# Constant setup on the Pool queue and its ordering, in a hand-synchronised gated cross-attention and expert block

A Trainium2 kernel in raw Bass, reviewed for correctness before it was run.

## The reference

~~~python
import numpy as np
import jax
import jax.numpy as jnp
def _softmax(x, axis=-1):
    return jax.nn.softmax(x, axis=axis)
def _gelu(x):
    return jax.nn.gelu(x, approximate=True)
def _silu(x):
    return jax.nn.silu(x)
def _sigmoid(x):
    return jax.nn.sigmoid(x)
def _layernorm(x, axis=-1, eps=1e-05):
    m = jnp.mean(x, axis=axis, keepdims=True)
    v = jnp.var(x, axis=axis, keepdims=True)
    return (x - m) / jnp.sqrt(v + eps)
def _scatter_add(tgt, idx, src, axis=0):
    return tgt.at[idx].add(src)
def _segment_sum(src, seg, n):
    return jax.ops.segment_sum(src, seg, n)
kernel_name = 'mk_flamingo_gated_d1_seqx_r4_d4fdd2'
def setup_inputs(seed: int=0):
    np.random.seed(seed)
    _w = jnp.asarray
    def _rec_inputs():
        import jax
        import jax.numpy as jnp
        _rk = jax.random.key(seed)
        x = 2.818e-05 + 1 * jax.random.normal(jax.random.fold_in(_rk, 1), (1, 2048, 256), jnp.float32)
        _lenS = 2048 - jax.random.randint(jax.random.fold_in(_rk, 7), (1,), 0, max(1, 2048 // 4) + 1, jnp.int32)
        _lenS2 = 1601 - jax.random.randint(jax.random.fold_in(_rk, 8), (1,), 0, max(1, 1601 // 4) + 1, jnp.int32)
        _ctx_1024P = jax.random.normal(jax.random.fold_in(_rk, 11), (1, 16, 256), jnp.float32)
        _ctx_1024c = jax.random.dirichlet(jax.random.fold_in(_rk, 511), 0.3 * jnp.ones((16,), jnp.float32), (1, 1601))
        _ctx_1024t = jnp.einsum('bsk,bkd->bsd', _ctx_1024c, _ctx_1024P)
        _ctx_1024t = _ctx_1024t * jax.lax.rsqrt(jnp.mean(jnp.square(_ctx_1024t)) + 1e-12) * 0.953939
        ctx_1024 = -0.000392918 + 0.999932 * (_ctx_1024t + 0.3 * jax.random.normal(jax.random.fold_in(_rk, 611), (1, 1601, 256), jnp.float32))
        _g = jax.random.normal(jax.random.fold_in(_rk, 9001), (2, 1), jnp.float32)
        _g = jnp.sign(_g) * jnp.maximum(jnp.abs(_g), 1.0) + (_g == 0) * 1.0
        g_xattn = _g[0]
        g_ffn = _g[1]
        return (x, ctx_1024, g_xattn, g_ffn)
    x, ctx_1024, g_xattn, g_ffn = _rec_inputs()
    def _L0_xattn_setup():
        import jax, jax.numpy as jnp
        import numpy as np
        key = jax.random.key(seed)
        k1, k2 = jax.random.split(key)
        B, S_ENC, S_DEC, D = (8, 512, 512, 256)
        enc_outputs = jax.random.normal(k1, (B, S_ENC, D), dtype=jnp.float32)
        dec_outputs = jax.random.normal(k2, (B, S_DEC, D), dtype=jnp.float32)
        return {'enc_outputs': enc_outputs, 'dec_outputs': dec_outputs}
    _L0_xattn_all = _L0_xattn_setup()
    _L0_xattn_in = {k: v for k, v in _L0_xattn_all.items() if k in ()}
    del _L0_xattn_all
    def _L0_ffn_setup():
        import jax, jax.numpy as jnp
        import numpy as np
        B, S, D, E, H, O = (4, 512, 256, 8, 512, 256)
        key = jax.random.key(seed)
        ks = jax.random.split(key, 8)
        sd = 1.0 / np.sqrt(D)
        sh = 1.0 / np.sqrt(H)
        return {'x': jax.random.normal(ks[0], (B, S, D), dtype=jnp.float32), 'gate_w': jax.random.uniform(ks[1], (D, E), jnp.float32, -sd, sd), 'gate_b': jax.random.uniform(ks[2], (E,), jnp.float32, -sd, sd), 'expert_w': jax.random.uniform(ks[3], (E, D, H), jnp.float32, -sd, sd), 'expert_b': jax.random.uniform(ks[4], (E, H), jnp.float32, -sd, sd), 'out_w': jax.random.uniform(ks[5], (H, O), jnp.float32, -sh, sh), 'out_b': jax.random.uniform(ks[6], (O,), jnp.float32, -sh, sh)}
    _L0_ffn_all = _L0_ffn_setup()
    _L0_ffn_in = {k: v for k, v in _L0_ffn_all.items() if k in ('gate_w', 'gate_b', 'expert_w', 'expert_b', 'out_w', 'out_b')}
    del _L0_ffn_all
    return {'x': x, 'ctx_1024': ctx_1024, 'g_xattn': g_xattn, 'g_ffn': g_ffn, 'L0_ffn_gate_w': _L0_ffn_in['gate_w'], 'L0_ffn_gate_b': _L0_ffn_in['gate_b'], 'L0_ffn_expert_w': _L0_ffn_in['expert_w'], 'L0_ffn_expert_b': _L0_ffn_in['expert_b'], 'L0_ffn_out_w': _L0_ffn_in['out_w'], 'L0_ffn_out_b': _L0_ffn_in['out_b']}
def reference(x, ctx_1024, g_xattn, g_ffn, L0_ffn_gate_w, L0_ffn_gate_b, L0_ffn_expert_w, L0_ffn_expert_b, L0_ffn_out_w, L0_ffn_out_b):
    import jax
    import jax.numpy as jnp
    def _L0_xattn_ref(enc_outputs, dec_outputs):
        import jax, jax.numpy as jnp
        import numpy as np
        a_t = jnp.einsum('bed,btd->bet', enc_outputs, dec_outputs)
        a_t = jax.nn.softmax(a_t, axis=-1)
        c_t = jnp.einsum('bet,bed->btd', a_t, enc_outputs)
        return c_t
    def _L0_ffn_ref(x, gate_w, gate_b, expert_w, expert_b, out_w, out_b):
        import jax, jax.numpy as jnp
        import numpy as np
        B, S, D, E, H, O = (4, 512, 256, 8, 512, 256)
        Bq, Sq, Dq = x.shape
        xt = x.reshape(-1, Dq)
        logits = xt @ gate_w + gate_b
        idx = jnp.argmax(logits, axis=-1)
        all_out = jnp.einsum('td,edh->teh', xt, expert_w) + expert_b[None]
        onehot = jax.nn.one_hot(idx, expert_w.shape[0], dtype=x.dtype)
        sel = jnp.einsum('te,teh->th', onehot, all_out)
        out = sel @ out_w + out_b
        return out.reshape(Bq, Sq, -1)
    x = x + jnp.tanh(g_xattn[0]) * _L0_xattn_ref(ctx_1024, _layernorm(x, axis=-1))
    x = x + jnp.tanh(g_ffn[0]) * _L0_ffn_ref(_layernorm(x, axis=-1), L0_ffn_gate_w, L0_ffn_gate_b, L0_ffn_expert_w, L0_ffn_expert_b, L0_ffn_out_w, L0_ffn_out_b)
    return x
_drawn_inputs = setup_inputs
def setup_inputs(seed=0):
    import zlib
    import numpy as np
    out = dict(_drawn_inputs(seed))
    spreads = {}
    factors = {'L0_ffn_expert_b': 6.845, 'L0_ffn_out_b': 5.484}
    for name, (base, spread) in spreads.items():
        noise = np.random.default_rng([zlib.crc32(name.encode()), seed]).standard_normal(out[name].shape)
        drawn = base * np.exp(spread * noise) if base else spread * noise
        out[name] = jnp.asarray(drawn.astype(out[name].dtype))
    for name, factor in factors.items():
        out[name] = (out[name] * factor).astype(out[name].dtype)
    return out
~~~

## The kernel before

This version failed with a data race:

~~~text
RaceCondition: Single-core race (core 0)
READ(ident) without proper synchronization with prior op WRITE(ident) which is Pool instruction #7, but this READ is only synchronized with Pool instructions through #5.
Prior Instruction I-102 :  PL TensorScalarAffineSelect out=[dt.float32@ident_set:[[128, 128], [1, 128]]] in=[R[Pool_val_1065353216_103], dt.float32@ident_set:[[128, 128], [1, 128]]] base=0 pattern=[[-1, 128]] channel_multiplier=1 compare_op=AluOpType.not_equal fill_value=nan  update:S[consts_ready]++1
Current Instruction I-117 :  PL TensorCopy out=[dt.float16@ident16_set:[[128, 128], [1, 128]]] in=[dt.float32@ident_set:[[128, 128], [1, 128]]]  update:S[consts_ready]++1
~~~

~~~python
from contextlib import ExitStack
import concourse.bass as bass
from concourse import mybir
ALU = mybir.AluOpType
ACT = mybir.ActivationFunctionType
F32 = mybir.dt.float32
F16 = mybir.dt.float16
AX_X = mybir.AxisListType.X
P = 128
BANK = 512
LN2 = 0.6931471805599453
PROB_SHIFT = 10 * LN2
CTX_SCALE = 2.0 ** 6
C_UNSCALE = 2.0 ** -16
W_SCALE = 2.0 ** 8
M_SCALE = 2.0 ** -8
OUT_UNSCALE = 2.0 ** -8
EPS = 1e-5
def bass_flamingo_gated_block(
    nc: bass.Bass,
    x: bass.AP,
    ctx_rows: bass.AP,
    g_xattn: bass.AP,
    g_ffn: bass.AP,
    gate_w: bass.AP,
    gate_b: bass.AP,
    expert_w: bass.AP,
    expert_b: bass.AP,
    out_w: bass.AP,
    out_b: bass.AP,
    out: bass.AP,
):
    _, T, D = x.shape
    S = ctx_rows.shape[1]
    NE, _, H = expert_w.shape
    O = out_w.shape[1]
    NT = T // P
    NS = -(-S // P)
    NF = S // P
    REST = S - NF * P
    KD = D // P
    KH = H // P
    NC = T // BANK
    NB = NE * O // BANK
    EPB = NE // NB
    WS = 3
    XG = 4
    NX = NT // XG
    assert KD == 2 and NC == 4 and NB == 4 and EPB == 2 and NS == NF + 1 and NS % 2 == 1 and D == O == 256
    def rows(j):
        return P if isinstance(j, int) is False or j < NF else REST
    with ExitStack() as stack:
        def sb(name, shape, dt):
            return stack.enter_context(nc.sbuf_tensor(name, shape, dt))
        def sem(name):
            return stack.enter_context(nc.semaphore(name))
        xt = sb("xt", [P, NT, D], F32)
        ctx = sb("ctx", [P, NS, D], F32)
        prob = sb("prob", [P, 2, T], F32)
        ynorm = prob[:, :, :].rearrange("p b (t d) -> p (b t) d", d=D)
        yT_hi = sb("yT_hi", [P, KD, T], F16)
        yT_lo = sb("yT_lo", [P, KD, T], F16)
        fold_hi, fold_lo = yT_hi, yT_lo
        cT_hi = sb("cT_hi", [P, NS, D], F16)
        cT_lo = sb("cT_lo", [P, NS, D], F16)
        ctxn_hi, ctxn_lo = cT_hi, cT_lo
        p_hi = sb("p_hi", [P, NS, T], F16)
        p_lo = sb("p_lo", [P, NS, T], F16)
        ew = sb("ew", [P, WS, KD, H], F32)
        ow_hi = sb("ow_hi", [P, KH, O], F16)
        ow_lo = sb("ow_lo", [P, KH, O], F16)
        area = sb("area", [P, KH * O], F32)
        ow = area[:, :].rearrange("p (c o) -> p c o", c=KH)
        wT = area[:, :].bitcast(F16).rearrange("p (b s c d) -> p b s c d", b=2, s=2, c=KH)
        y2 = area[:, 0:2 * D].rearrange("p (b d) -> p b d", b=2)
        y2T = area[:, 2 * D:4 * D].bitcast(F16).rearrange("p (b s k t) -> p b s k t", b=2, s=2, k=KD)
        eb = sb("eb", [64, H], F32)
        ebT_hi = sb("ebT_hi", [P, KH, 64], F16)
        ebT_lo = sb("ebT_lo", [P, KH, 64], F16)
        bias_f = sb("bias_f", [64, O], F32)
        ob = sb("ob", [64, O], F32)
        bias2 = sb("bias2", [64, O], F16)
        gw = sb("gw", [P, KD, NE], F32)
        gw_hi = sb("gw_hi", [P, KD, NE], F16)
        gw_lo = sb("gw_lo", [P, KD, NE], F16)
        gb = sb("gb", [P, NE], F32)
        gates = sb("gates", [P, 2], F32)
        tgates = sb("tgates", [P, 2], F32)
        gscale = sb("gscale", [P, 3], F32)
        ctxn = sb("ctxn", [P, D], F32)
        ident = sb("ident", [P, P], F32)
        ident16 = sb("ident16", [P, P], F16)
        desc = sb("desc", [P, NE], F32)
        held = sb("held", [P, 1], F32)
        eps = sb("eps", [P, 1], F32)
        stat6 = sb("stat6", [P, NT, 6], F32)
        stat2 = sb("stat2", [P, NT, 2], F32)
        sd = sb("sd", [P, NT], F32)
        rs = sb("rs", [P, NT], F32)
        nmr = sb("nmr", [P, NT], F32)
        smax = sb("smax", [P, NS], F32)
        nbias = sb("nbias", [P, NS], F32)
        zsum = sb("zsum", [P, NS], F32)
        rz = sb("rz", [P, NS], F32)
        bstat6 = sb("bstat6", [P, 2, 6], F32)
        bstat2 = sb("bstat2", [P, 2, 2], F32)
        bsd = sb("bsd", [P, 2], F32)
        brs = sb("brs", [P, 2], F32)
        bnmr = sb("bnmr", [P, 2], F32)
        lg = sb("lg", [P, NE], F32)
        lmax = sb("lmax", [P, 1], F32)
        wsel = sb("wsel", [P, NE], F32)
        wmax = sb("wmax", [P, 1], F32)
        mask = sb("mask", [P, NE], F32)
        onehot = sb("onehot", [P, P], F16)
        onehotT = sb("onehotT", [P, P], F16)
        ps = stack.enter_context(nc.psum_tensor("ps", [P, 8, BANK], F32))
        ps16 = ps[:, 7, 256:384].bitcast(F16)
        C_BANK, FFN_BANK, T_BANK, G_BANK = 0, 2, 6, 7
        logits_ps = ps[:, G_BANK, 0:NE]
        bias_ps = ps[:, G_BANK, 0:O]
        x_loaded = [sem(f"x_loaded{g}") for g in range(NX)]
        ctx_loaded = [sem(f"ctx_loaded{g}") for g in range(4)]
        small_loaded = sem("small_loaded")
        bias_loaded = sem("bias_loaded")
        ow_loaded = sem("ow_loaded")
        ew_loaded = [sem(f"ew_loaded{s}") for s in range(WS)]
        ew_used = sem("ew_used")
        out_stored = sem("out_stored")
        ident_zeroed = sem("ident_zeroed")
        consts_ready = sem("consts_ready")
        gate_zeroed = sem("gate_zeroed")
        stat6_done = sem("stat6_done")
        stat2_done = sem("stat2_done")
        sd_ready = sem("sd_ready")
        rs_done = sem("rs_done")
        nmr_done = sem("nmr_done")
        y_ready = sem("y_ready")
        tr_ready = sem("tr_ready")
        tr_hi_done = sem("tr_hi_done")
        tr_lo_done = sem("tr_lo_done")
        tanh_done = sem("tanh_done")
        gscale_ready = sem("gscale_ready")
        scores_ready = sem("scores_ready")
        smax_done = sem("smax_done")
        nbias_ready = sem("nbias_ready")
        exp_done = sem("exp_done")
        p_hi_ready = sem("p_hi_ready")
        p_lo_ready = sem("p_lo_ready")
        rz_ready = sem("rz_ready")
        ctxn_done = sem("ctxn_done")
        ctxn_hi_done = sem("ctxn_hi_done")
        ctxn_ready = sem("ctxn_ready")
        ow_scaled = sem("ow_scaled")
        ow_hi_done = sem("ow_hi_done")
        small_ready = sem("small_ready")
        ebT_ready = sem("ebT_ready")
        ebT_hi_done = sem("ebT_hi_done")
        ebT_lo_done = sem("ebT_lo_done")
        bias_acc = sem("bias_acc")
        bias_step = sem("bias_step")
        wT_ready = sem("wT_ready")
        wT_hi_done = sem("wT_hi_done")
        wT_lo_done = sem("wT_lo_done")
        fold_ready = sem("fold_ready")
        fold_hi_done = sem("fold_hi_done")
        fold_lo_done = sem("fold_lo_done")
        c_ready = sem("c_ready")
        x1_done = sem("x1_done")
        b6_done = sem("b6_done")
        b2_done = sem("b2_done")
        bsd_ready = sem("bsd_ready")
        brs_done = sem("brs_done")
        bnmr_ready = sem("bnmr_ready")
        y2_ready = sem("y2_ready")
        y2T_ready = sem("y2T_ready")
        y2T_hi_done = sem("y2T_hi_done")
        y2T_lo_done = sem("y2T_lo_done")
        logits_ready = sem("logits_ready")
        lg_done = sem("lg_done")
        lmax_done = sem("lmax_done")
        wsel_done = sem("wsel_done")
        wmax_done = sem("wmax_done")
        mask_done = sem("mask_done")
        onehot_ready = sem("onehot_ready")
        onehotT_ready = sem("onehotT_ready")
        onehotT_done = sem("onehotT_done")
        bias_ready = sem("bias_ready")
        bank_ready = sem("bank_ready")
        acc_done = sem("acc_done")
        x_view = x.rearrange("a (p i) d -> p (a i) d", i=NT)
        out_view = out.rearrange("a (p i) d -> p (a i) d", i=NT)
        ctx_full = ctx_rows[:, 0:NF * P, :].rearrange("a (p j) d -> p (a j) d", j=NF)
        ctx_rest = ctx_rows[0, NF * P:S, :]
        CG = NF // 3
        NCG = (NS + 1) // 2
        order = [("c", 0)]
        for c in range(NC):
            order += [("x", 2 * c), ("x", 2 * c + 1), ("c", c + 1)]
            if c:
                order.append(("s", c - 1))
        order += [("s", NC - 1)] + [("c", g) for g in range(NC + 1, NCG)]
        groups = [g for g in order if g[0] != "s"]
        NG = len(groups)
        TR_RING = 4
        def group_io(n):
            kind, g = groups[n]
            bank = ps[:, 4 + n % TR_RING, :]
            if kind == "x":
                src = bank.rearrange("p (k c) -> p k c", k=KD)
                return src, [t[:, :, 2 * g * P:2 * (g + 1) * P] for t in (yT_hi, yT_lo)]
            if g < NCG - 1:
                src = bank.rearrange("p (j c) -> p j c", j=2)
                return src, [t[:, 2 * g:2 * g + 2, :] for t in (cT_hi, cT_lo)]
            src = bank[:, 0:D].rearrange("p (k c) -> p k c", k=KD)[:, :, 0:REST]
            return src, [t[:, NS - 1, :].rearrange("p (k c) -> p k c", k=KD)[:, :, 0:REST] for t in (cT_hi, cT_lo)]
        block = stack.enter_context(nc.Block())
        @block.sync
        def _(sp):
            for g in range(NX):
                sp.dma_start(xt[:, XG * g:XG * (g + 1), :], x_view[:, XG * g:XG * (g + 1), :]).then_inc(x_loaded[g], 16)
            sp.dma_start(gates[:, 0:1], g_xattn.rearrange("(a b) -> a b", a=1).broadcast_to([P, 1])).then_inc(small_loaded, 16)
            sp.dma_start(gates[:, 1:2], g_ffn.rearrange("(a b) -> a b", a=1).broadcast_to([P, 1])).then_inc(small_loaded, 16)
            sp.dma_start(gw[:, :, :], gate_w.rearrange("(k p) e -> p k e", p=P)).then_inc(small_loaded, 16)
            sp.dma_start(gb[:, :], gate_b.rearrange("(a e) -> a e", a=1).broadcast_to([P, NE])).then_inc(small_loaded, 16)
            sp.dma_start(ow, out_w.rearrange("(c p) o -> p c o", p=P)).then_inc(ow_loaded, 16)
            sp.dma_start(ob[:, :], out_b.rearrange("(a o) -> a o", a=1).broadcast_to([64, O])).then_inc(bias_loaded, 16)
            sp.wait_ge(gate_zeroed, 1)
            sp.dma_start(eb[0:NE, :], expert_b).then_inc(bias_loaded, 16)
            sp.dma_start(eb[32:32 + NE, :], expert_b).then_inc(bias_loaded, 16)
            for e in range(NE):
                if e >= WS:
                    sp.wait_ge(ew_used, KD * (e - WS + 1))
                sp.dma_start(ew[:, e % WS, :, :], expert_w[e].rearrange("(k p) h -> p k h", p=P)).then_inc(ew_loaded[e % WS], 16)
            with sp.Fori(0, NT) as i:
                sp.wait_ge(acc_done, (NE + 1) * i + (NE + 1))
                sp.dma_start(out_view[:, bass.ds(i, 1), :], xt[:, bass.ds(i, 1), :]).then_inc(out_stored, 16)
            sp.wait_ge(out_stored, 16 * NT)
        @block.gpsimd
        def _(pool):
            nc.gpsimd.memset(ident[:, :], 0.0).then_inc(ident_zeroed, 1)
            pool.wait_ge(ident_zeroed, 1)
            nc.gpsimd.affine_select(out=ident[:, :], in_=ident[:, :], compare_op=ALU.not_equal, fill=1.0,
                                    base=0, pattern=[[-1, P]], channel_multiplier=1).then_inc(consts_ready, 1)
            nc.gpsimd.memset(eps[:, :], EPS).then_inc(consts_ready, 1)
            nc.gpsimd.memset(eb[:, :], 0.0).then_inc(gate_zeroed, 1)
            nc.gpsimd.memset(bias2[:, :], 0.0).then_inc(consts_ready, 1)
            nc.gpsimd.memset(onehot[:, :], 0.0).then_inc(consts_ready, 1)
            for e in range(NE):
                nc.gpsimd.memset(desc[:, e:e + 1], float(NE - e)).then_inc(consts_ready, 1)
            nc.gpsimd.tensor_copy(ident16[:, :], ident[:, :]).then_inc(consts_ready, 1)
            pool.wait_ge(small_loaded, 64)
            nc.gpsimd.tensor_scalar(gw[:, :, :], gw[:, :, :], W_SCALE, None, ALU.mult).then_inc(ow_scaled, 1)
            nc.gpsimd.tensor_scalar(gb[:, :], gb[:, :], W_SCALE, None, ALU.mult).then_inc(small_ready, 1)
            pool.wait_ge(ow_loaded, 16)
            nc.gpsimd.tensor_scalar(ow, ow, W_SCALE, None, ALU.mult).then_inc(ow_scaled, 1)
            pool.wait_ge(ow_scaled, 2)
            nc.gpsimd.tensor_copy(gw_hi[:, :, :], gw[:, :, :]).then_inc(ow_hi_done, 1)
            nc.gpsimd.tensor_copy(ow_hi[:, :, :], ow).then_inc(ow_hi_done, 1)
            pool.wait_ge(ow_hi_done, 2)
            nc.gpsimd.tensor_tensor(gw_lo[:, :, :], gw[:, :, :], gw_hi[:, :, :], ALU.subtract).then_inc(small_ready, 1)
            nc.gpsimd.tensor_tensor(ow_lo[:, :, :], ow, ow_hi[:, :, :], ALU.subtract).then_inc(small_ready, 1)
            def normalise_context(j, r):
                hi = ctxn_hi[0:r, bass.ds(j, 1), :].rearrange("p a d -> p (a d)")
                lo = ctxn_lo[0:r, bass.ds(j, 1), :].rearrange("p a d -> p (a d)")
                pool.wait_ge(ctxn_done, j + 1)
                nc.gpsimd.tensor_copy(hi, ctxn[0:r, :]).then_inc(ctxn_hi_done, 1)
                pool.wait_ge(ctxn_hi_done, j + 1)
                nc.gpsimd.tensor_tensor(lo, ctxn[0:r, :], hi, ALU.subtract).then_inc(ctxn_ready, 1)
            with pool.Fori(0, NF) as j:
                normalise_context(j, P)
            normalise_context(NF, REST)
        @block.scalar
        def _(act):
            for g in range(3):
                act.dma_start(ctx[:, CG * g:CG * (g + 1), :], ctx_full[:, CG * g:CG * (g + 1), :]).then_inc(ctx_loaded[g], 16)
            act.dma_start(ctx[0:REST, NF, :], ctx_rest).then_inc(ctx_loaded[3], 16)
            act.wait_ge(consts_ready, 2)
            def root(g):
                act.wait_ge(stat2_done, XG * (g + 1))
                nc.scalar.activation(sd[:, XG * g:XG * (g + 1)], stat2[:, XG * g:XG * (g + 1), 1], ACT.Sqrt,
                                     bias=eps[:, 0:1]).then_inc(sd_ready, 1)
            root(0)
            nx = 0
            for n, (kind, g) in enumerate(groups):
                src, (hi, _) = group_io(n)
                act.wait_ge(tr_ready, n + 1)
                nc.scalar.activation(hi, src, ACT.Copy).then_inc(tr_hi_done, 1)
                if kind == "c" and 0 <= g < NX - 1:
                    root(g + 1)
            act.wait_ge(small_loaded, 64)
            nc.scalar.activation(tgates[:, :], gates[:, :], ACT.Tanh).then_inc(tanh_done, 1)
            def softmax(j, b, r, first=False):
                act.wait_ge(nbias_ready, j + 1)
                if not first:
                    act.wait_ge(p_lo_ready, j - 1)
                nc.scalar.activation(prob[0:r, b, :], ps[0:r, 4 * b:4 * b + 4, :].rearrange("p a c -> p (a c)"), ACT.Exp,
                                     bias=nbias[0:r, bass.ds(j, 1)], accum_out=zsum[0:r, bass.ds(j, 1)]).then_inc(exp_done, 1)
                act.wait_ge(exp_done, j + 1)
                nc.scalar.activation(p_hi[0:r, bass.ds(j, 1), :].rearrange("p a t -> p (a t)"), prob[0:r, b, :],
                                     ACT.Copy).then_inc(p_hi_ready, 1)
            softmax(0, 0, P, first=True)
            softmax(1, 1, P, first=True)
            with act.Fori(1, NF // 2) as h:
                j = 2 * h
                softmax(j, 0, P)
                softmax(j + 1, 1, P)
            softmax(NF, 0, REST)
            act.wait_ge(ebT_ready, 1)
            nc.scalar.activation(ebT_hi[:, :, :], ps[:, 6, 0:KH * 64].rearrange("p (c e) -> p c e", c=KH), ACT.Copy,
                                 scale=W_SCALE).then_inc(ebT_hi_done, 1)
            def weight_hi(n, b):
                act.wait_ge(wT_ready, n + 1)
                if not (isinstance(n, int) and n < 2):
                    act.wait_ge(fold_ready, n - 1)
                nc.scalar.activation(wT[:, b, 0, :, :], ps[:, 4 + b, :].rearrange("p (c d) -> p c d", c=KH), ACT.Copy,
                                     scale=W_SCALE).then_inc(wT_hi_done, 1)
            def fold_hi_copy(n, b, e, k):
                act.wait_ge(fold_ready, n + 1)
                nc.scalar.activation(fold_hi[:, k, bass.ds(e * O, O)], ps[:, 6 + b, 0:O], ACT.Copy,
                                     scale=gscale[:, 1:2]).then_inc(fold_hi_done, 1)
            weight_hi(0, 0)
            weight_hi(1, 1)
            fold_hi_copy(0, 0, 0, 0)
            with act.Fori(1, NE) as e:
                weight_hi(2 * e, 0)
                fold_hi_copy(2 * e - 1, 1, e - 1, 1)
                weight_hi(2 * e + 1, 1)
                fold_hi_copy(2 * e, 0, e, 0)
            fold_hi_copy(2 * NE - 1, 1, NE - 1, 1)
            def onehot_out(i):
                act.wait_ge(onehotT_ready, i + 1)
                nc.scalar.activation(onehotT[:, :], ps16[:, 0:P], ACT.Copy).then_inc(onehotT_done, 1)
            def y2T_out(i, b):
                act.wait_ge(y2T_ready, i + 1)
                if not (isinstance(i, int) and i < 2):
                    act.wait_ge(bank_ready, NB * (i - 1))
                nc.scalar.activation(y2T[:, b, 0, :, :], ps[:, T_BANK, 0:D].rearrange("p (k t) -> p k t", k=KD),
                                     ACT.Copy).then_inc(y2T_hi_done, 1)
            def norm2(i, b):
                act.wait_ge(b2_done, i + 1)
                nc.scalar.activation(bsd[:, b:b + 1], bstat2[:, b, 1:2], ACT.Sqrt, bias=eps[:, 0:1]).then_inc(bsd_ready, 1)
                act.wait_ge(bnmr_ready, i + 1)
                if not (isinstance(i, int) and i < 2):
                    act.wait_ge(y2T_ready, i - 1)
                nc.scalar.activation(y2[:, b, :], xt[:, bass.ds(i, 1), :].rearrange("p a d -> p (a d)"), ACT.Identity,
                                     bias=bnmr[:, b:b + 1], scale=brs[:, b:b + 1]).then_inc(y2_ready, 1)
            act.wait_ge(fold_ready, 2 * NE)
            norm2(0, 0)
            y2T_out(0, 0)
            norm2(1, 1)
            with act.Fori(1, NT // 2) as h:
                s = 2 * h
                for u in range(2):
                    onehot_out(s + u - 2)
                    y2T_out(s + u - 1, 1 - u)
                    norm2(s + u, u)
            onehot_out(NT - 2)
            y2T_out(NT - 1, 1)
            onehot_out(NT - 1)
        @block.vector
        def _(dve):
            def statistics(g):
                dve.wait_ge(x_loaded[g], 16)
                for i in range(XG * g, XG * (g + 1)):
                    nc.vector.bn_stats(stat6[:, i, :], xt[:, i, :]).then_inc(stat6_done, 1)
                dve.wait_ge(stat6_done, XG * (g + 1))
                for i in range(XG * g, XG * (g + 1)):
                    nc.vector.bn_aggr(stat2[:, i, :], stat6[:, i, :]).then_inc(stat2_done, 1)
            def normalise(g):
                w = slice(XG * g, XG * (g + 1))
                dve.wait_ge(sd_ready, g + 1)
                nc.vector.reciprocal(rs[:, w], sd[:, w]).then_inc(rs_done, 1)
                dve.wait_ge(rs_done, g + 1)
                nc.vector.scalar_tensor_tensor(out=nmr[:, w], in0=stat2[:, w, 0], scalar=-1.0, in1=rs[:, w],
                                               op0=ALU.mult, op1=ALU.mult).then_inc(nmr_done, 1)
                dve.wait_ge(nmr_done, g + 1)
                for i in range(XG * g, XG * (g + 1)):
                    nc.vector.tensor_scalar(ynorm[:, i, :], xt[:, i, :], rs[:, i:i + 1], nmr[:, i:i + 1],
                                            ALU.mult, ALU.add).then_inc(y_ready, 1)
            statistics(0)
            normalise(0)
            for n, (kind, g) in enumerate(groups):
                if kind == "c" and g < NX - 1:
                    statistics(g + 1)
                src, (hi, lo) = group_io(n)
                dve.wait_ge(tr_hi_done, n + 1)
                nc.vector.tensor_tensor(lo, src, hi, ALU.subtract).then_inc(tr_lo_done, 1)
                if kind == "c" and g < NX - 1:
                    normalise(g + 1)
            dve.wait_ge(tanh_done, 1)
            for n, (col, scale) in enumerate(((0, CTX_SCALE), (1, M_SCALE), (1, W_SCALE))):
                nc.vector.tensor_scalar(gscale[:, n:n + 1], tgates[:, col:col + 1], scale, None, ALU.mult).then_inc(gscale_ready, 1)
            def row_max(j, b, r):
                dve.wait_ge(scores_ready, j + 1)
                c = bass.ds(j, 1)
                nc.vector.tensor_reduce(smax[0:r, c], ps[0:r, 4 * b:4 * b + 4, :].rearrange("p a c -> p (a c)"), AX_X,
                                        ALU.max).then_inc(smax_done, 1)
                dve.wait_ge(smax_done, j + 1)
                nc.vector.tensor_scalar(nbias[0:r, c], smax[0:r, c], -1.0, PROB_SHIFT, ALU.mult, ALU.add).then_inc(nbias_ready, 1)
            def split_prob(j, b, r):
                c = bass.ds(j, 1)
                dve.wait_ge(exp_done, j + 1)
                nc.vector.reciprocal(rz[0:r, c], zsum[0:r, c]).then_inc(rz_ready, 1)
                dve.wait_ge(rz_ready, j + 1)
                if not (isinstance(j, int) and j < 1):
                    dve.wait_ge(ctxn_ready, j)
                nc.vector.tensor_scalar(ctxn[0:r, :], ctx[0:r, c, :].rearrange("p a d -> p (a d)"), rz[0:r, c],
                                        gscale[0:r, 0:1], ALU.mult, ALU.mult).then_inc(ctxn_done, 1)
                dve.wait_ge(p_hi_ready, j + 1)
                nc.vector.tensor_tensor(p_lo[0:r, c, :].rearrange("p a t -> p (a t)"), prob[0:r, b, :],
                                        p_hi[0:r, c, :].rearrange("p a t -> p (a t)"), ALU.subtract).then_inc(p_lo_ready, 1)
            row_max(0, 0, P)
            row_max(1, 1, P)
            split_prob(0, 0, P)
            with dve.Fori(1, NF // 2) as h:
                j = 2 * h
                row_max(j, 0, P)
                split_prob(j - 1, 1, P)
                row_max(j + 1, 1, P)
                split_prob(j, 0, P)
            row_max(NF, 0, REST)
            split_prob(NF - 1, 1, P)
            split_prob(NF, 0, REST)
            dve.wait_ge(ebT_hi_done, 1)
            nc.vector.scalar_tensor_tensor(out=ebT_lo[:, :, :], in0=ps[:, 6, 0:KH * 64].rearrange("p (c e) -> p c e", c=KH),
                                           scalar=W_SCALE, in1=ebT_hi[:, :, :], op0=ALU.mult,
                                           op1=ALU.subtract).then_inc(ebT_lo_done, 1)
            def weight_lo(n, b):
                dve.wait_ge(wT_hi_done, n + 1)
                nc.vector.scalar_tensor_tensor(out=wT[:, b, 1, :, :], in0=ps[:, 4 + b, :].rearrange("p (c d) -> p c d", c=KH),
                                               scalar=W_SCALE, in1=wT[:, b, 0, :, :], op0=ALU.mult,
                                               op1=ALU.subtract).then_inc(wT_lo_done, 1)
            def fold_lo_part(n, b, e, k):
                dve.wait_ge(fold_hi_done, n + 1)
                w = bass.ds(e * O, O)
                nc.vector.scalar_tensor_tensor(out=fold_lo[:, k, w], in0=ps[:, 6 + b, 0:O], scalar=gscale[:, 1:2],
                                               in1=fold_hi[:, k, w], op0=ALU.mult, op1=ALU.subtract).then_inc(fold_lo_done, 1)
            weight_lo(0, 0)
            dve.wait_ge(bias_acc, 1)
            dve.wait_ge(bias_loaded, 48)
            nc.vector.scalar_tensor_tensor(out=bias_f[:, :], in0=ps[0:64, 7, 0:O], scalar=C_UNSCALE, in1=ob[:, :],
                                           op0=ALU.mult, op1=ALU.add).then_inc(bias_step, 1)
            dve.wait_ge(bias_step, 1)
            nc.vector.tensor_scalar(bias_f[:, :], bias_f[:, :], gscale[0:64, 2:3], None, ALU.mult).then_inc(bias_step, 1)
            dve.wait_ge(bias_step, 2)
            dve.wait_ge(consts_ready, 3)
            nc.vector.tensor_copy(bias2[0:NE, :], bias_f[0:NE, :]).then_inc(bias_step, 1)
            nc.vector.tensor_copy(bias2[32:32 + NE, :], bias_f[32:32 + NE, :]).then_inc(bias_step, 1)
            dve.wait_ge(bias_step, 4)
            nc.vector.tensor_tensor(bias2[32:32 + NE, :], bias_f[32:32 + NE, :], bias2[32:32 + NE, :],
                                    ALU.subtract).then_inc(bias_step, 1)
            weight_lo(1, 1)
            fold_lo_part(0, 0, 0, 0)
            with dve.Fori(1, NE) as e:
                weight_lo(2 * e, 0)
                fold_lo_part(2 * e - 1, 1, e - 1, 1)
                weight_lo(2 * e + 1, 1)
                fold_lo_part(2 * e, 0, e, 0)
            fold_lo_part(2 * NE - 1, 1, NE - 1, 1)
            def xtile(i):
                return xt[:, bass.ds(i, 1), :].rearrange("p a d -> p (a d)")
            def choose(i):
                dve.wait_ge(logits_ready, i + 1)
                nc.vector.tensor_tensor(lg[:, :], logits_ps, gb[:, :], ALU.add).then_inc(lg_done, 1)
                dve.wait_ge(lg_done, i + 1)
                nc.vector.tensor_reduce(lmax[:, :], lg[:, :], AX_X, ALU.max).then_inc(lmax_done, 1)
                dve.wait_ge(lmax_done, i + 1)
                nc.vector.scalar_tensor_tensor(out=wsel[:, :], in0=lg[:, :], scalar=lmax[:, 0:1], in1=desc[:, :],
                                               op0=ALU.is_equal, op1=ALU.mult).then_inc(wsel_done, 1)
                dve.wait_ge(wsel_done, i + 1)
                nc.vector.tensor_reduce(wmax[:, :], wsel[:, :], AX_X, ALU.max).then_inc(wmax_done, 1)
                dve.wait_ge(wmax_done, i + 1)
                if not (isinstance(i, int) and i < 1):
                    dve.wait_ge(onehotT_ready, i)
                for h in range(2):
                    ins = nc.vector.tensor_scalar(onehot[:, 32 * h:32 * h + NE], wsel[:, :], wmax[:, 0:1], None, ALU.is_equal)
                ins.then_inc(onehot_ready, 1)
                nc.vector.tensor_scalar(mask[:, :], wsel[:, :], wmax[:, 0:1], OUT_UNSCALE, ALU.is_equal,
                                        ALU.mult).then_inc(mask_done, 1)
            def residual(i, b):
                dve.wait_ge(c_ready, i + 1)
                nc.vector.scalar_tensor_tensor(out=xtile(i), in0=ps[:, C_BANK + b, 0:D], scalar=C_UNSCALE, in1=xtile(i),
                                               op0=ALU.mult, op1=ALU.add).then_inc(x1_done, 1)
                dve.wait_ge(x1_done, i + 1)
                nc.vector.memset(held[:, :], 0.0)
                nc.vector.bn_stats(bstat6[:, b, :], xtile(i)).then_inc(b6_done, 1)
                dve.wait_ge(b6_done, i + 1)
                nc.vector.memset(held[:, :], 0.0)
                nc.vector.bn_aggr(bstat2[:, b, :], bstat6[:, b, :]).then_inc(b2_done, 1)
                dve.wait_ge(bsd_ready, i + 1)
                nc.vector.reciprocal(brs[:, b:b + 1], bsd[:, b:b + 1]).then_inc(brs_done, 1)
                dve.wait_ge(brs_done, i + 1)
                nc.vector.scalar_tensor_tensor(out=bnmr[:, b:b + 1], in0=bstat2[:, b, 0:1], scalar=-1.0,
                                               in1=brs[:, b:b + 1], op0=ALU.mult, op1=ALU.mult).then_inc(bnmr_ready, 1)
            def y2T_low(i, b):
                dve.wait_ge(y2T_hi_done, i + 1)
                nc.vector.tensor_tensor(y2T[:, b, 1, :, :], ps[:, T_BANK, 0:D].rearrange("p (k t) -> p k t", k=KD),
                                        y2T[:, b, 0, :, :], ALU.subtract).then_inc(y2T_lo_done, 1)
            def combine(i):
                dve.wait_ge(bias_ready, i + 1)
                dve.wait_ge(y2_ready, i + 1)
                nc.vector.scalar_tensor_tensor(out=xtile(i), in0=bias_ps, scalar=OUT_UNSCALE, in1=xtile(i),
                                               op0=ALU.mult, op1=ALU.add).then_inc(acc_done, 1)
                dve.wait_ge(mask_done, i + 1)
                for e in range(NE):
                    if e % EPB == 0:
                        dve.wait_ge(bank_ready, NB * i + e // EPB + 1)
                    dve.wait_ge(acc_done, (NE + 1) * i + e + 1)
                    nc.vector.scalar_tensor_tensor(out=xtile(i), in0=ps[:, FFN_BANK + e // EPB, (e % EPB) * O:(e % EPB + 1) * O],
                                                   scalar=mask[:, e:e + 1], in1=xtile(i),
                                                   op0=ALU.mult, op1=ALU.add).then_inc(acc_done, 1)
            dve.wait_ge(small_ready, 3)
            dve.wait_ge(consts_ready, 13)
            residual(0, 0)
            y2T_low(0, 0)
            residual(1, 1)
            with dve.Fori(1, NT // 2) as h:
                s = 2 * h
                for u in range(2):
                    choose(s + u - 2)
                    y2T_low(s + u - 1, 1 - u)
                    residual(s + u, u)
                    combine(s + u - 2)
            choose(NT - 2)
            y2T_low(NT - 1, 1)
            combine(NT - 2)
            choose(NT - 1)
            combine(NT - 1)
        @block.tensor
        def _(pe):
            def transposes(n):
                kind, g = groups[n]
                bank = ps[:, 4 + n % TR_RING, :]
                if n >= TR_RING:
                    pe.wait_ge(tr_hi_done, n - TR_RING + 1)
                    pe.wait_ge(tr_lo_done, n - TR_RING + 1)
                if kind == "x":
                    pe.wait_ge(y_ready, 2 * g + 2)
                    for k in range(KD):
                        for h in range(2):
                            ins = nc.tensor.transpose(bank[:, (2 * k + h) * P:(2 * k + h + 1) * P],
                                                      ynorm[:, 2 * g + h, k * P:(k + 1) * P], ident[:, :])
                else:
                    last = g == NCG - 1
                    pe.wait_ge(ctx_loaded[3 if last else (2 * g + 1) // CG], 16)
                    pe.wait_ge(ctx_loaded[3 if last else 2 * g // CG], 16)
                    r = REST if last else P
                    for h in range(1 if last else 2):
                        for k in range(KD):
                            c = (2 * h + k) * P
                            ins = nc.tensor.transpose(bank[:, c:c + r], ctx[0:r, 2 * g + h, k * P:(k + 1) * P], ident[0:r, 0:r])
                ins.then_inc(tr_ready, 1)
            def score_products(j, b, r, chunks):
                for k in range(KD):
                    for part, others in ((cT_hi, (yT_hi, yT_lo)), (cT_lo, (yT_hi,))):
                        w = part[:, bass.ds(j, 1), :].rearrange("p a d -> p (a d)")[:, k * P:k * P + r]
                        for other in others:
                            for c in chunks:
                                first = k == 0 and part is cT_hi and other is yT_hi
                                last = k == KD - 1 and part is cT_lo
                                ins = nc.tensor.matmul(ps[0:r, 4 * b + c, :], w, other[:, k, c * BANK:(c + 1) * BANK],
                                                       start=first, stop=last)
                return ins
            def scores(j, b, r):
                if not (isinstance(j, int) and j < 2):
                    pe.wait_ge(exp_done, j - 1)
                score_products(j, b, r, range(NC)).then_inc(scores_ready, 1)
            pe.wait_ge(consts_ready, 1)
            n = 0
            for kind, g in order:
                if kind != "s":
                    transposes(n)
                    n += 1
                    continue
                need = groups.index(("x", 2 * g + 1)) + 1
                pe.wait_ge(tr_hi_done, need)
                pe.wait_ge(tr_lo_done, need)
                ins = score_products(0, 0, P, [g])
                if g == NC - 1:
                    ins.then_inc(scores_ready, 1)
            pe.wait_ge(tr_hi_done, NG)
            pe.wait_ge(tr_lo_done, NG)
            scores(1, 1, P)
            with pe.Fori(1, NF // 2) as h:
                j = 2 * h
                scores(j, 0, P)
                scores(j + 1, 1, P)
            scores(NF, 0, REST)
            pe.wait_ge(exp_done, NF)
            pe.wait_ge(bias_loaded, 48)
            for c in range(KH):
                ins = nc.tensor.transpose(ps[:, 6, 64 * c:64 * (c + 1)], eb[:, c * P:(c + 1) * P], ident[0:64, 0:64])
            ins.then_inc(ebT_ready, 1)
            def weight_transposes(n, b, slot, k):
                if not (isinstance(n, int) and n < 2):
                    pe.wait_ge(wT_lo_done, n - 1)
                for c in range(KH):
                    ins = nc.tensor.transpose(ps[:, 4 + b, c * P:(c + 1) * P], ew[:, slot, k, c * P:(c + 1) * P], ident[:, :])
                ins.then_inc(wT_ready, 1)
                return ins
            def fold_products(n, b):
                pe.wait_ge(wT_hi_done, n + 1)
                pe.wait_ge(wT_lo_done, n + 1)
                if not (isinstance(n, int) and n < 2):
                    pe.wait_ge(fold_lo_done, n - 1)
                m = 0
                for c in range(KH):
                    for part, other in ((0, ow_hi), (0, ow_lo), (1, ow_hi)):
                        ins = nc.tensor.matmul(ps[:, 6 + b, 0:O], wT[:, b, part, c, :], other[:, c, :],
                                               start=m == 0, stop=m == 3 * KH - 1)
                        m += 1
                ins.then_inc(fold_ready, 1)
            pe.wait_ge(small_ready, 3)
            pe.wait_ge(ew_loaded[0], 16)
            weight_transposes(0, 0, 0, 0)
            pe.wait_ge(ebT_lo_done, 1)
            m = 0
            for c in range(KH):
                for part, other in ((ebT_hi, ow_hi), (ebT_hi, ow_lo), (ebT_lo, ow_hi)):
                    ins = nc.tensor.matmul(ps[0:64, 7, 0:O], part[:, c, :], other[:, c, :],
                                           start=m == 0, stop=m == 3 * KH - 1)
                    m += 1
            ins.then_inc(bias_acc, 1)
            weight_transposes(1, 1, 0, 1)
            fold_products(0, 0)
            for e in range(1, NE):
                pe.wait_ge(ew_loaded[e % WS], 16 * (e // WS + 1))
                weight_transposes(2 * e, 0, e % WS, 0)
                if e == 1:
                    pe.wait_ge(bias_step, 1)
                fold_products(2 * e - 1, 1)
                weight_transposes(2 * e + 1, 1, e % WS, 1)
                fold_products(2 * e, 0)
            fold_products(2 * NE - 1, 1)
            def attend(i, b):
                if not (isinstance(i, int) and i < 2):
                    pe.wait_ge(x1_done, i - 1)
                m = 0
                for j in range(NS):
                    r = P if j < NF else REST
                    for left, right in ((p_hi, ctxn_hi), (p_hi, ctxn_lo), (p_lo, ctxn_hi)):
                        ins = nc.tensor.matmul(ps[:, C_BANK + b, 0:D], left[0:r, j, bass.ds(i * P, P)], right[0:r, j, :],
                                               start=m == 0, stop=m == 3 * NS - 1)
                        m += 1
                ins.then_inc(c_ready, 1)
            def y2_transposes(i, b):
                pe.wait_ge(y2_ready, i + 1)
                if not (isinstance(i, int) and i < 1):
                    pe.wait_ge(y2T_lo_done, i)
                for k in range(KD):
                    ins = nc.tensor.transpose(ps[:, T_BANK, k * P:(k + 1) * P], y2[:, b, k * P:(k + 1) * P], ident[:, :])
                ins.then_inc(y2T_ready, 1)
            def logits(i, b):
                pe.wait_ge(y2T_hi_done, i + 1)
                pe.wait_ge(y2T_lo_done, i + 1)
                if not (isinstance(i, int) and i < 1):
                    pe.wait_ge(acc_done, (NE + 1) * (i - 1) + 1)
                m = 0
                for k in range(KD):
                    for part, other in ((0, gw_hi), (0, gw_lo), (1, gw_hi)):
                        ins = nc.tensor.matmul(logits_ps, y2T[:, b, part, k, :], other[:, k, :], start=m == 0, stop=m == 3 * KD - 1)
                        m += 1
                ins.then_inc(logits_ready, 1)
            def onehot_transpose(i):
                pe.wait_ge(onehot_ready, i + 1)
                nc.tensor.transpose(ps16[:, 0:P], onehot[:, :], ident16[:, :]).then_inc(onehotT_ready, 1)
            def bias_product(i):
                pe.wait_ge(onehotT_done, i + 1)
                nc.tensor.matmul(bias_ps, onehotT[0:64, :], bias2[:, :], start=True, stop=True).then_inc(bias_ready, 1)
            def experts(i, b):
                for q in range(NB):
                    if not (isinstance(i, int) and i < 1):
                        pe.wait_ge(acc_done, (NE + 1) * (i - 1) + EPB * (q + 1) + 1)
                    m = 0
                    for k in range(KD):
                        for part, other in ((0, fold_hi), (0, fold_lo), (1, fold_hi)):
                            ins = nc.tensor.matmul(ps[:, FFN_BANK + q, :], y2T[:, b, part, k, :], other[:, k, q * BANK:(q + 1) * BANK],
                                                   start=m == 0, stop=m == 3 * KD - 1)
                            m += 1
                    ins.then_inc(bank_ready, 1)
                    if q == 0:
                        bias_product(i)
            pe.wait_ge(exp_done, NS)
            pe.wait_ge(p_lo_ready, NS)
            pe.wait_ge(p_hi_ready, NS)
            pe.wait_ge(ctxn_ready, NS)
            attend(0, 0)
            pe.wait_ge(fold_hi_done, 2 * NE)
            pe.wait_ge(fold_lo_done, 2 * NE)
            pe.wait_ge(bias_step, 5)
            attend(1, 1)
            y2_transposes(0, 0)
            logits(0, 0)
            def steps(s):
                for u in range(2):
                    attend(s + u, u)
                    onehot_transpose(s + u - 2)
                    y2_transposes(s + u - 1, 1 - u)
                    experts(s + u - 2, u)
                    logits(s + u - 1, 1 - u)
            steps(2)
            with pe.Fori(2, NT // 2) as h:
                steps(2 * h)
            onehot_transpose(NT - 2)
            y2_transposes(NT - 1, 1)
            experts(NT - 2, 0)
            logits(NT - 1, 1)
            onehot_transpose(NT - 1)
            experts(NT - 1, 1)
_INS = ['x', 'ctx_1024', 'g_xattn', 'g_ffn', 'L0_ffn_gate_w', 'L0_ffn_gate_b', 'L0_ffn_expert_w', 'L0_ffn_expert_b',
        'L0_ffn_out_w', 'L0_ffn_out_b']
_OUTS = [((1, 2048, 256), 'float32')]
def kernel(**inputs):
    import numpy as _np
    import concourse.bacc as _bacc
    from concourse import mybir as _mybir
    from concourse.bass_utils import run_bass_kernel_spmd as _run
    nc = _bacc.Bacc("TRN2", target_bir_lowering=False, num_devices=1)
    arrays, args = {}, []
    for name in _INS:
        a = _np.ascontiguousarray(inputs[name])
        arrays[f"in_{name}_dram"] = a
        args.append(nc.dram_tensor(f"in_{name}_dram", a.shape, _mybir.dt.from_np(a.dtype), kind="ExternalInput").ap())
    for i, (shape, dtype) in enumerate(_OUTS):
        dt = _mybir.dt.from_np(_np.dtype(dtype))
        args.append(nc.dram_tensor(f"out_{i}_dram", shape, dt, kind="ExternalOutput").ap())
    bass_flamingo_gated_block(nc, *args)
    r = _run(nc, [arrays], core_ids=[0])
    got = tuple(r.results[0][f"out_{i}_dram"] for i in range(len(_OUTS)))
    return got[0]
~~~

## The change

The kernel runs layernorm, cross-attention with a softmax over decoder tokens, a gated residual, a second layernorm and an argmax-routed expert layer. It uses fp16 high/low splits on TensorE and hand-written semaphores on every engine. The change makes Pool wait for the identity matrix to be complete before it casts it to the fp16 copy used for the one-hot transpose. `consts_ready` reaches 1 when the `affine_select` finishes, so a wait on 1 orders the cast after that write.

~~~diff
--- before.py
+++ after.py
@@ -247,8 +247,9 @@
             nc.gpsimd.memset(bias2[:, :], 0.0).then_inc(consts_ready, 1)
             nc.gpsimd.memset(onehot[:, :], 0.0).then_inc(consts_ready, 1)
             for e in range(NE):
                 nc.gpsimd.memset(desc[:, e:e + 1], float(NE - e)).then_inc(consts_ready, 1)
+            pool.wait_ge(consts_ready, 1)
             nc.gpsimd.tensor_copy(ident16[:, :], ident[:, :]).then_inc(consts_ready, 1)
             pool.wait_ge(small_loaded, 64)
             nc.gpsimd.tensor_scalar(gw[:, :, :], gw[:, :, :], W_SCALE, None, ALU.mult).then_inc(ow_scaled, 1)
             nc.gpsimd.tensor_scalar(gb[:, :], gb[:, :], W_SCALE, None, ALU.mult).then_inc(small_ready, 1)
~~~

## The check

The check is the build for the chip, then a run in the instruction-level simulator with its race detector on. The run must end, and the outputs must be finite and agree with the reference within bounds. The ways it can end:

A. it passes
B. a data race: two accesses to the same memory (SBUF, PSUM or DRAM) that nothing orders, a PSUM bank conflict among them
C. a semaphore race: a wait that different increments can meet, or an increment or clear that is not ordered with a wait and can change what the wait sees
D. deadlock or hang: instructions wait on each other for ever, whether the build finds the cycle, the simulator stops, or the run times out
E. NaN or inf turns up in an output or on the way
F. wrong values: finite, but they differ from the reference by more than the check allows
G. a read of memory that was never written or still holds another tile's data, or an access out of bounds
H. the build refuses the kernel: no space, an operand or instruction that the hardware rules do not allow, or a check of the builder such as low-precision accumulation
I. the chip stops the program with an error

## The review, before the run

**The edited place.** `affine_select` on `ident` is the first increment of `consts_ready`, and every increment of that semaphore comes from Pool in program order. `pool.wait_ge(consts_ready, 1)` therefore covers the write that the race report named. The race report shows that this cast needs a wait or an explicit drain after the `affine_select`. The total is 1+1+1+1+8+1 = 13, which matches `dve.wait_ge(consts_ready, 13)`. ACT's wait for 2 covers `eps`, and DVE's wait for 3 covers the `bias2` memset.

**Rest of Pool.** `gw`, `gb` and `ow` are scaled after full DMA counts (64 and 16). The high parts wait for `ow_scaled` 2, and the low parts wait for `ow_hi_done` 2. Safe.

**`area` reuse.** `ow` is overwritten by `wT`. ACT writes `wT` after `wT_ready`, and PE raises that only after `small_ready` 3, whose last increment is Pool's `ow_lo`. Safe.

**Transpose ring (banks 4–7).** There are 15 groups. PE waits for `tr_hi_done` and `tr_lo_done` at n-3 before reusing a bank, and DVE reads after ACT. Safe.

**`ynorm` over `prob`.** The first Exp follows `nbias_ready`, which follows `scores_ready`, which follows every x transpose. Safe.

**Scores and softmax (13 context tiles).**
- `exp_done` at j-1 guards the PSUM banks.
- `p_lo_ready` at j-1 guards `prob`.
- `ctxn_ready` at j guards `ctxn`.
- `ctxn_hi` overwrites `cT_hi` row j only after Exp j, so after its score matmuls.

**`gscale_ready` is never waited on.** DVE waits on its own later `smax_done` before using `gscale`, which covers the earlier writes. Safe.

**Bias path.** Bank 6 is read by ACT and then by DVE. PE waits for `ebT_lo_done`. Bank 7 is protected by `bias_step` 1 before `fold_products(1, 1)`. `bias_loaded` totals 48. Safe.

**Expert weight ring: the least trustworthy place.** `ew` has `WS = 3` slots for `NE = 8` experts. SP refills a slot under `if e >= WS: sp.wait_ge(ew_used, KD * (e - WS + 1))`, so e = 3 needs `ew_used` ≥ 2 and e = 7 needs 10.

A search of all five engine blocks finds `ew_used` only at its creation and in this wait. `weight_transposes` ends with `ins.then_inc(wT_ready, 1)` and `return ins`. Every caller drops the returned instruction, so nobody attaches the slot-release increment. `ew_used` stays 0.

The resulting state:
- SP issues expert loads 0, 1 and 2, then stops at e = 3. It never reaches the store loop.
- PE handles e = 1 and e = 2, giving `wT_ready` = 6 and `fold_ready` = 5. At e = 3 it waits for `ew_loaded[0]` ≥ 32, which holds 16.
- ACT waits in `weight_hi(6, 0)` for `wT_ready` 7.
- DVE waits in `weight_lo(6, 0)` for `wT_hi_done` 7.
- Pool has finished, and nothing left can raise any of these semaphores.

The earlier version stopped at a Pool instruction near the start of the kernel, so its report says nothing about this stretch. No unordered pair turned up between the fixed cast and the stall. The fold banks are guarded by `wT_lo_done` and `fold_lo_done` at n-1, and `wT` by `fold_ready` at n-1.

**Numerics, behind the stall.** `PROB_SHIFT` multiplies both `prob` and its accumulated `zsum` by 2^10, so the factor cancels through `rz`. The attention product then carries only `CTX_SCALE` = 2^6, yet `residual` applies `C_UNSCALE` = 2^-16. The attention term looks 1024 times too small. It would give wrong values if the run could finish.

**Build.** The previous version built and reached simulation, and the change adds only one wait. The SBUF tensors come to roughly 193 KiB per partition, which fits.

Chances: A 1%, B 6%, C 1%, D 87%, E 1%, F 2%, G 1%, H 1%, I 0%.
Forecast: D

## The result

The version deadlocked.

~~~text
DeadlockException: Deadlock detected!
simulate(): machine quiescent with 6 timeline(s) still parked — deadlock:
  core 0 I-1391: parked on SemWait { wait: SyncWait { sync_type: semaphore, id: 111, ant_name: Some("ew_loaded0"), wait_mode: sem_ge_imm, wait_value: Some(32), wait_reg: None }, receive_overhead_ns: 12 }
  core 0 I-2384: parked on SemWait { wait: SyncWait { sync_type: semaphore, id: 96, ant_name: Some("barrier_Pool_Activation_PE_DVE_SP_gather"), wait_mode: sem_ge_imm, wait_value: Some(4), wait_reg: None }, receive_overhead_ns: 8 }
  core 0 I-2412: parked on DeviceAcquire { device: Engine { engine: DVE, component: WAIT_STAGE }, role: OTHER, parts: DeviceParts { mask: 65535, mode: 0 } }
  core 0 I-283: parked on SemWait { wait: SyncWait { sync_type: semaphore, id: 148, ant_name: Some("wT_ready"), wait_mode: sem_ge_reg, wait_value: None, wait_reg: Some("Activation_tmp_279") }, receive_overhead_ns: 4 }
  core 0 I-646: parked on SemWait { wait: SyncWait { sync_type: semaphore, id: 149, ant_name: Some("wT_hi_done"), wait_mode: sem_ge_reg, wait_value: None, wait_reg: Some("DVE_tmp_643") }, receive_overhead_ns: 7 }
  core 0 I-69: parked on SemWait { wait: SyncWait { sync_type: semaphore, id: 114, ant_name: Some("ew_used"), wait_mode: sem_ge_imm, wait_value: Some(2), wait_reg: None }, receive_overhead_ns: 0 }
  The program has branches, so an instruction said to be still to come may never run.
  Core 0: SP is stuck at I-69 (DMACopy, kernel.py:234): ew_used (Sem114) is 0 and must be >= 2. Nothing found on this core adds to it.
  Core 0: PE is stuck at I-1391 (EventSemaphore, just before kernel.py:600): ew_loaded0 (Sem111) is 16 and must be >= 32. SP I-69 (DMACopy, kernel.py:234) would add 16, but SP is stuck at it; 1 more instruction would add to it.
  Core 0: DVE is stuck at I-646 (TensorScalarPtr, kernel.py:432): wT_hi_done (Sem149) is 6 and must be >= 7. ACT I-285 (Activation, kernel.py:317) adds 1 on each pass of its loop, and ACT is stuck in that loop at I-283; 1 more instruction would add to it.
  Core 0: PL is stuck at I-2384 (EventSemaphore, just after kernel.py:270): barrier_Pool_Activation_PE_DVE_SP_gather (Sem96) is 0 and must be >= 4. SP I-2381 (Drain) would add 1, but comes 13 instructions after I-69, where SP is stuck; 3 more instructions would add to it.
  Core 0: ACT is stuck at I-283 (RegisterAlu, just before kernel.py:317): wT_ready (Sem148) is 6 and must be >= 7. PE I-1395 (Matmult, kernel.py:600) would add 1, but comes 4 instructions after I-1391, where PE is stuck; 9 more instructions would add to it.
~~~

## The repair

A later version passed the same check. Against the failing version:

~~~diff
--- before.py
+++ after.py
@@ -10,7 +10,7 @@
 BANK = 512
 LN2 = 0.6931471805599453
 PROB_SHIFT = 10 * LN2
-CTX_SCALE = 2.0 ** 6
+CTX_SCALE = 2.0 ** 16
 C_UNSCALE = 2.0 ** -16
 W_SCALE = 2.0 ** 8
 M_SCALE = 2.0 ** -8
@@ -125,7 +125,6 @@
         bias_loaded = sem("bias_loaded")
         ow_loaded = sem("ow_loaded")
         ew_loaded = [sem(f"ew_loaded{s}") for s in range(WS)]
-        ew_used = sem("ew_used")
         out_stored = sem("out_stored")
         ident_zeroed = sem("ident_zeroed")
         consts_ready = sem("consts_ready")
@@ -230,7 +229,7 @@
             sp.dma_start(eb[32:32 + NE, :], expert_b).then_inc(bias_loaded, 16)
             for e in range(NE):
                 if e >= WS:
-                    sp.wait_ge(ew_used, KD * (e - WS + 1))
+                    sp.wait_ge(wT_ready, KD * (e - WS + 1))
                 sp.dma_start(ew[:, e % WS, :, :], expert_w[e].rearrange("(k p) h -> p k h", p=P)).then_inc(ew_loaded[e % WS], 16)
             with sp.Fori(0, NT) as i:
                 sp.wait_ge(acc_done, (NE + 1) * i + (NE + 1))
~~~

## Which parts matter

Each of these was run through the same check:

- only the part of the repair at lines 13 to 13 (from `CTX_SCALE = 2.0 ** 6`) of the failing version: deadlocked, as before
- only the part of the repair at lines 233 to 233 (from `sp.wait_ge(ew_used, KD * (e - WS + 1))`) of the failing version: gave wrong values ("output 0 (1, 2048, 256): relative error 8.742e-01 (under 2e-2 is asked for); farthest at (0, 326, 82): -2.7033140659332275 for -93.01588439941406")
- the repair without its part at lines 13 to 13 (from `CTX_SCALE = 2.0 ** 6`) of the failing version: gave wrong values ("output 0 (1, 2048, 256): relative error 8.742e-01 (under 2e-2 is asked for); farthest at (0, 326, 82): -2.7033140659332275 for -93.01588439941406")
- the repair without its part at lines 128 to 128 (from `ew_used = sem("ew_used")`) of the failing version: passed the check

## Why

**The fault.** SP refills the three expert-weight slots under this guard:

`if e >= WS:`
`sp.wait_ge(ew_used, KD * (e - WS + 1))`

With `WS = 3` and `KD = 2`, the first guarded trip is e = 3, and it asks for `ew_used` ≥ 2. `ew_used` appears only where it is created and in this wait. No `then_inc` names it, so it stays 0. The tool agrees: "ew_used (Sem114) is 0 and must be >= 2. Nothing found on this core adds to it."

**How the other engines stop.** In SP's order, the loads for e = 0, 1 and 2 come first, then the wait, then the load for e = 3 that would add the second 16 to `ew_loaded[0]`.

In PE's order, two transpose groups precede its expert loop, and trips e = 1 and e = 2 add two each. That leaves `wT_ready` at 6. Trip e = 3 begins with `pe.wait_ge(ew_loaded[e % WS], 16 * (e // WS + 1))`, which is `ew_loaded[0]` ≥ 32. What could still add to it is SP's held load for e = 3 and the later one for e = 6, both behind SP's wait, so PE waits for SP. The report gives "ew_loaded0 (Sem111) is 16 and must be >= 32".

PE's seventh `wT_ready` increment comes after that wait. ACT has made six `weight_hi` copies and stops in `weight_hi(6, 0)`, waiting for 7. DVE stops in `weight_lo(6, 0)`, waiting for `wT_hi_done` 7 behind ACT. Pool has finished its own work and stands at the closing barrier, waiting for the other four.

This is a chain, not a cycle. DVE waits for ACT, ACT for PE and PE for SP, and SP waits for an increment that does not exist.

**The edit under review.** The added `pool.wait_ge(consts_ready, 1)` has no part in the stall. The earlier version held the same `ew_used` lines, but its run ended at the reported race on `ident`, so its report could not show this fault. This run reports no race and reaches the expert loop.

**The repair.** The line that removes the deadlock is the new wait on `wT_ready`. Each `weight_transposes` call reads one half of a slot and increments `wT_ready` on its last transpose. At e = 3 a count of 2 means both halves of expert 0 in slot 0 have been read. At e = 7 a count of 10 means experts 0 to 4 are done, and expert 4 held slot 1, which expert 7 takes. The wait therefore states the real condition for reusing a slot, so it is a cure and not a way to silence the checker. With that line alone the run ended, though with wrong values.

**A second, separate fault.** `CTX_SCALE` does not affect the stall: changed alone, the kernel "deadlocked, as before". The factor 2^10 from `PROB_SHIFT` enters both `prob` and `zsum` and cancels through `rz`. That leaves 2^6 from `CTX_SCALE` against 2^-16 from `C_UNSCALE`, so the attention term is 1024 times too small. With the stall removed and this left in, the relative error was 8.742e-01. Raising it to 2^16 makes the two scales cancel.

Removing the declaration of `ew_used` is tidying: the repair without that part passed.

**Not settled.** The report lists a sixth parked timeline, I-2412, on the DVE wait stage, and its summary does not explain it. Whether the version before the edit would have deadlocked once past its race was not run.

## On a chip

A chip would be expected to hang in the same place, because the code contains no instruction that raises `ew_used` and SP's wait could never be met. The Trainium skill, "Debugging Trainium Hangs", lists unsatisfiable semaphore waits among the causes of kernel hangs; no chip run is shown.

## The review in hindsight

The review was right on the letter and on the cause. The deciding step was the search behind "A search of all five engine blocks finds `ew_used` only at its creation and in this wait", followed by counting each engine forward. Its `wT_ready` = 6, `ew_loaded[0]` = 16 against 32, and the waits for 7 on ACT and DVE all appear in the tool's report. It also noticed that the earlier report ended too soon to vouch for this stretch, and it foresaw the wrong scale behind the stall, which the part runs confirm.

One flaw is real. The review says "The SBUF tensors come to roughly 193 KiB per partition, which fits." Summing the `sb(...)` shapes gives about 207 KiB without any padding. `p_hi` and `p_lo` alone take 104 KiB. The Trainium skill, "SBUF — State Buffer", puts the usable space at about 208 KiB, so the margin is thin and not comfortable. The conclusion held because the kernel built, but the figure was not worked out with care.

## What to carry to other kernels

For every semaphore that guards the reuse of a slot, find the instruction that increments it before counting thresholds; a wait with no producer stops the kernel at the first trip beyond the ring depth, here e = 3 with three slots. When a fix clears an error raised early in a run, read everything after that point as untested. An increment that already marks the last read of a slot, such as `wT_ready` here, is a candidate for the release signal; check that its count matches the slot's owner and that every read of the slot is complete when it fires. Where paired scales are meant to cancel, multiply all of them out, because a stall can hide a wrong product.
